# A change to a kernel

A Trainium2 kernel in Tile for eight cores. Each change is traced through the code before it is run; then its result is given, and at the end why.

## The inputs

From the reference program:

~~~python
kernel_name = 'mk_seq_postln_d1_jaxref_r4_8d1ddb'
~~~

The reference program's inputs, by name, type and shape, before any split over the cores:

~~~text
L0_attn_x: bfloat16 [4, 1024, 512]
L0_attn_Wq: bfloat16 [512, 1024]
L0_attn_Wk: bfloat16 [512, 256]
L0_attn_Wv: bfloat16 [512, 256]
L0_attn_Wo: bfloat16 [1024, 512]
L0_attn_lambda_q1: bfloat16 [32]
L0_attn_lambda_k1: bfloat16 [32]
L0_attn_lambda_q2: bfloat16 [32]
L0_attn_lambda_k2: bfloat16 [32]
L0_attn_gn_w: bfloat16 [1024]
L0_attn_gn_b: bfloat16 [1024]
L0_ffn_W_up: bfloat16 [2048, 512]
L0_ffn_W_gate: bfloat16 [2048, 512]
L0_ffn_W_down: bfloat16 [512, 2048]
~~~

## The kernel

This version passes the check below.

~~~python
import math
import ml_dtypes
import numpy as np
import concourse.bass as bass
import concourse.tile as tile
from concourse import mybir
from concourse.replica_groups import PhysicalAddress, get_dma_mask_from_physical, logical_to_physical_core_id
BF = mybir.dt.bfloat16
F32 = mybir.dt.float32
I32 = mybir.dt.int32
ACT = mybir.ActivationFunctionType
ALU = mybir.AluOpType
AX = mybir.AxisListType
ENG = mybir.EngineType
GROUP = [list(range(8))]
T = 1024
SCALE = 1.0 / math.sqrt(32.0)
LIMIT = 70.0
def input_shard_spec():
    j = ("core_b", "hbm")
    r = ("core_a", "core_b", "hbm")
    return {
        "L0_attn_Wq": (None, j),
        "L0_attn_Wk": (None, j),
        "L0_attn_Wv": (None, j),
        "L0_attn_gn_w": (j,),
        "L0_attn_gn_b": (j,),
        "L0_ffn_W_up": (r, None),
        "L0_ffn_W_gate": (r, None),
        "L0_ffn_W_down": (None, r),
    }
def _tables():
    d = np.arange(128) % 32
    inv = 1.0 / 10000.0 ** ((d // 2) * 2 / 32.0)
    ang = inv[:, None] * np.arange(T)[None, :]
    cossin = np.concatenate([np.cos(ang), np.sin(ang)], axis=1)
    rot = np.zeros((128, 128), np.float32)
    for p in range(0, 128, 2):
        rot[p + 1, p] = -1.0
        rot[p, p + 1] = 1.0
    ident = np.eye(128, dtype=np.float32)
    blk = np.kron(np.eye(2), np.ones((64, 64))).astype(np.float32) / 64.0
    heads = np.kron(np.eye(4), np.ones((32, 1)))
    sel = np.zeros((128, 3, 12), np.float32)
    for n in range(3):
        sel[:, n, 4 * n : 4 * n + 4] = heads
    bf = ml_dtypes.bfloat16
    return cossin.astype(bf), np.concatenate([rot, ident, sel.reshape(128, 36)], axis=1).astype(bf), blk
class Slots:
    def tile(self, *a, **k):
        return self.pool.tile(*a, **k)
class Two:
    def __init__(self, pool):
        self.pool, self.order, self.held = pool, ["m0", "m1"], set()
        self.used, self.step = {}, 0
    def free(self):
        for t in self.order:
            if t not in self.held:
                return t, self.used.get(t) == self.step
        return None, True
    def tile(self, shape, dtype, tag=None, name=None, hold=False):
        t, _ = self.free()
        self.order.remove(t)
        self.order.append(t)
        self.used[t] = self.step
        if hold:
            self.held.add(t)
        tile = self.pool.tile(shape, dtype, tag=t, name=name)
        self.last = t
        return tile
    def close(self, t):
        self.held.discard(t)
        self.used[t] = self.step
def kernel(tc, ins, outs):
    nc = tc.nc
    x = ins["L0_attn_x"]
    out = outs[0]
    cossin_np, rotid_np, blk_np = _tables()
    cs_d = nc.inline_tensor(cossin_np, name="cs_tab")
    ri_d = nc.inline_tensor(rotid_np, name="ri_tab")
    bo_d = nc.inline_tensor(blk_np, name="bo_tab")
    with (
        tc.tile_pool(name="const", bufs=1) as cp,
        tc.tile_pool(name="big", bufs=5) as bp,
        tc.tile_pool(name="work", bufs=2) as wp,
        tc.tile_pool(name="psM", bufs=1, space=bass.MemoryType.PSUM) as psM_,
        tc.manual_schedule(engines={ENG.PE, ENG.Activation, ENG.Pool, ENG.DVE}),
    ):
        pid = nc.sync.partition_id()
        psS = Slots()
        psM = Two(psM_)
        xt = [bp.tile([128, 8, 512], BF, tag="big", name=f"x{b}") for b in range(2)]
        xsrc = [x[bass.ds((pid // 4) * 2 + b, 1), :, :].rearrange("o (n p) d -> p (o n) d", p=128) for b in range(2)]
        cs_src = cs_d[:, :].rearrange("p (c t) -> p c t", c=2)
        rotid = cp.tile([128, 292], BF, name="rotid")
        rot = rotid[:, 0:128]
        ident = rotid[:, 128:256]
        sel = rotid[:, 256:292].rearrange("p (n m) -> p n m", n=3)
        wk1 = cp.tile([128, 4, 64], BF, name="wk1")
        wq = cp.tile([128, 4, 256], BF, name="wq")
        wv = cp.tile([128, 4, 64], BF, name="wv")
        cs = cp.tile([128, 2, T], BF, name="cs")
        wnat = bp.tile([128, 4, 1024], BF, tag="big", name="wnat")
        wu_n = wnat[:, 0, :].rearrange("p (n d) -> p n d", n=2)
        wg_n = wnat[:, 1, :].rearrange("p (n d) -> p n d", n=2)
        wd_n = wnat[:, 2, :].rearrange("p (n d) -> p n d", n=4)
        lam4 = cp.tile([128, 4, 32], BF, name="lam4")
        gnwb = cp.tile([128, 2, 2], BF, name="gnwb")
        bones = cp.tile([128, 128], F32, name="bones")
        wo = cp.tile([128, 8, 512], BF, name="wo")
        xres = cp.tile([128, 4, 512], BF, name="xres")
        nc.scalar.dma_start(out=rotid[:], in_=ri_d[:, :])
        nc.scalar.dma_start(out=wk1[:], in_=ins["L0_attn_Wk"][:, :].rearrange("(k p) f -> p k f", p=128))
        nc.scalar.dma_start(out=wq[:], in_=ins["L0_attn_Wq"][:, :].rearrange("(k p) f -> p k f", p=128))
        def load_x(b, n0):
            for n in range(n0, n0 + 4, 2):
                nc.sync.dma_start(out=xt[b][:, n : n + 2, :], in_=xsrc[b][:, n : n + 2, :])
        load_x(0, 0)
        nc.sync.dma_start(out=cs[:, :, 0:512], in_=cs_src[:, :, 0:512])
        nc.sync.dma_start(out=wv[:], in_=ins["L0_attn_Wv"][:, :].rearrange("(k p) f -> p k f", p=128))
        load_x(0, 4)
        nc.sync.dma_start(out=cs[:, :, 512:T], in_=cs_src[:, :, 512:T])
        for n, k in enumerate(("q1", "k1", "q2", "k2")):
            nc.sync.dma_start(out=lam4[:, n, :], in_=ins["L0_attn_lambda_" + k][None, :].to_broadcast([128, 32]))
        nc.sync.dma_start(out=wu_n, in_=ins["L0_ffn_W_up"][:, :].rearrange("(n p) d -> p n d", p=128))
        nc.sync.dma_start(out=wg_n, in_=ins["L0_ffn_W_gate"][:, :].rearrange("(n p) d -> p n d", p=128))
        nc.sync.dma_start(out=wd_n, in_=ins["L0_ffn_W_down"][:, :].rearrange("(n p) e -> p n e", p=128))
        load_x(1, 0)
        load_x(1, 4)
        nc.sync.dma_start(out=gnwb[:, 0, :], in_=ins["L0_attn_gn_w"][:].rearrange("(b p) -> p b", p=128))
        nc.sync.dma_start(out=gnwb[:, 1, :], in_=ins["L0_attn_gn_b"][:].rearrange("(b p) -> p b", p=128))
        nc.sync.dma_start(out=bones[:], in_=bo_d[:, :])
        nc.sync.dma_start(out=wo[:], in_=ins["L0_attn_Wo"][:, :].rearrange("(k p) d -> p k d", p=128))
        nc.sync.dma_start(out=xres[:], in_=x[:, bass.ds(pid * 128, 128), :].rearrange("b p d -> p b d"))
        warm = cp.tile([128, 512], BF, name="warm")
        nc.vector.memset(warm[:], 0.0)
        vaug = [cp.tile([128, 8, 65], BF, name=f"va{b}") for b in range(2)]
        neghalf = cp.tile([128, 2], F32, name="neghalf")
        nc.gpsimd.memset(neghalf[:], -0.5)
        for b in range(2):
            nc.gpsimd.memset(vaug[b][:, :, 64:65], 1.0)
        onesf = cp.tile([128, 128], F32, name="onesf")
        nc.gpsimd.memset(onesf[:], 1.0 / (2048 * 512))
        tri = cp.tile([128, 128], BF, name="tri")
        nc.gpsimd.memset(tri[:], 1.0)
        nc.gpsimd.affine_select(out=tri[:], in_=tri[:], pattern=[[1, 128]], compare_op=ALU.is_ge, fill=0.0, base=0, channel_multiplier=-1)
        ones12 = cp.tile([12, 128], F32, name="ones12")
        nc.gpsimd.memset(ones12[:], 1.0)
        wk = cp.tile([128, 4, 2, 64], BF, name="wk")
        for c in range(2):
            nc.vector.tensor_copy(out=wk[:, :, c, :], in_=wk1[:])
        qk = [cp.tile([128, 3, T], BF, name=f"qr{b}") for b in range(2)]
        OTs = [bp.tile([128, 2, T], BF, tag="OT", bufs=2, name=f"OT{b}") for b in range(2)]
        peak = [cp.tile([12, 2], F32, name=f"peak{b}") for b in range(2)]
        keys = [cp.tile([128, T], BF, name="keys0")[:], cs[:, 0, :]]
        flags = [cp.tile([1, 1], I32, name=f"flag{b}") for b in range(2)]
        class Project:
            def __init__(self, b):
                self.b = b
                self.xT = bp.tile([128, 4, T], BF, tag="big", name=f"xT{b}")
                self.state = {}
            def xpose(self, n, act=False):
                b = self.b
                pt = psM.tile([128, 2, 4, 128], BF, tag="m", name=f"pt{b}_{n}")
                for a in range(2):
                    for k in range(4):
                        nc.tensor.transpose(pt[:, a, k, :], xt[b][:, n + a, k * 128 : (k + 1) * 128], ident)
                dst = self.xT[:, :, n * 128 : (n + 2) * 128].rearrange("p k (a c) -> p a k c", a=2)
                if act:
                    nc.scalar.copy(out=dst, in_=pt[:])
                else:
                    nc.vector.tensor_copy(out=dst, in_=pt[:])
            def proj(self, h, blk, dense=False):
                b = self.b
                if dense:
                    pp = psS.tile([128, 2, 512], F32, tag="S", name=f"pp{b}{h}{blk}")
                    dst, rdst = pp[:, 0, :], pp[:, 1, :]
                else:
                    pp = psM.tile([128, 512], F32, tag="m", name=f"pp{b}{h}{blk}")
                    dst, rdst = pp[:], None
                for k in range(4):
                    w = wk[:, k, :, :] if blk == 2 else wq[:, k, blk * 128 : (blk + 1) * 128]
                    nc.tensor.matmul(dst, lhsT=w, rhs=self.xT[:, k, h * 512 : (h + 1) * 512], start=(k == 0), stop=(k == 3))
                qs = wp.tile([128, 512], BF, tag="qs", bufs=3, name=f"qs{b}{h}{blk}")
                if dense:
                    nc.scalar.copy(out=qs[:], in_=dst)
                else:
                    nc.vector.tensor_copy(out=qs[:], in_=dst)
                t1 = wp.tile([128, 512], BF, tag="t1", name=f"t1{b}{h}{blk}")
                eng = nc.vector if blk == 2 and dense else nc.gpsimd
                eng.tensor_tensor(out=t1[:], in0=qs[:], in1=cs[:, 0, h * 512 : h * 512 + 512], op=ALU.mult)
                sq = self.squares(h)[:, blk, :]
                if dense and blk == 1:
                    nc.scalar.activation(out=sq, in_=qs[:], func=ACT.Square)
                else:
                    nc.vector.tensor_tensor(out=sq, in0=qs[:], in1=qs[:], op=ALU.mult)
                self.state[h, blk] = (qs, t1, rdst)
            def rope(self, h, blk):
                b, qr = self.b, qk[self.b]
                qs, t1, pr = self.state.pop((h, blk))
                if pr is None:
                    prt = psM.tile([128, 512], F32, tag="m", name=f"pr{b}{h}{blk}")
                    pr = prt[:]
                nc.tensor.matmul(pr, lhsT=rot, rhs=qs[:], start=True, stop=True)
                t2 = wp.tile([128, 512], BF, tag="t2", name=f"t2{b}{h}{blk}")
                nc.vector.tensor_tensor(out=t2[:], in0=pr, in1=cs[:, 1, h * 512 : h * 512 + 512], op=ALU.mult)
                nc.vector.tensor_tensor(out=qr[:, blk, h * 512 : (h + 1) * 512], in0=t1[:], in1=t2[:], op=ALU.add)
            def squares(self, h):
                return OTs[1 if self.b else h][:].rearrange("p a (c t) -> p (a c) t", c=2)
            def norms(self, h):
                b = self.b
                pn = psM.tile([12, 512], F32, tag="m", name=f"pn{b}{h}")
                for n in range(3):
                    nc.tensor.matmul(pn[:], lhsT=sel[:, n, :], rhs=self.squares(h)[:, n, :], start=(n == 0), stop=(n == 2))
                nc.vector.tensor_reduce(out=peak[b][:, h : h + 1], in_=pn[:], axis=AX.X, op=ALU.max)
            def suspects(self):
                b = self.b
                self.bad = bad = cp.tile([12, 2], F32, name=f"bad{b}")
                nc.vector.tensor_scalar(out=bad[:], in0=peak[b][:], scalar1=LIMIT / SCALE, scalar2=None, op0=ALU.is_gt)
            def verdict(self):
                b = self.b
                pb = psM.tile([128, 2], F32, tag="m", name=f"pb{b}")
                nc.tensor.matmul(pb[:], lhsT=ones12[:], rhs=self.bad[:], start=True, stop=True)
                tot = cp.tile([128, 1], F32, name=f"tot{b}")
                nc.vector.tensor_reduce(out=tot[:], in_=pb[:], axis=AX.X, op=ALU.add)
                good = cp.tile([128, 1], F32, name=f"good{b}")
                nc.vector.tensor_scalar(out=good[:], in0=tot[:], scalar1=0.5, scalar2=None, op0=ALU.is_lt)
                nc.vector.tensor_scalar(out=keys[b], in0=qk[b][:, 2, :], scalar1=good[:, 0:1], scalar2=None, op0=ALU.mult)
                nc.vector.tensor_copy(out=flags[b][:], in_=tot[0:1, :])
            def vproj(self, h):
                b = self.b
                pv = psM.tile([128, 4, 64], F32, tag="m", name=f"pv{b}{h}")
                for n in range(4):
                    for k in range(4):
                        nc.tensor.matmul(pv[:, n, :], lhsT=self.xT[:, k, (4 * h + n) * 128 : (4 * h + n + 1) * 128], rhs=wv[:, k, :], start=(n == 0 and k == 0), stop=(k == 3), skip_group_check=True)
                nc.vector.tensor_copy(out=vaug[b][:, 4 * h : 4 * h + 4, 0:64], in_=pv[:])
            def dense(self):
                if self.b == 0:
                    self.xpose(0)
                    self.xpose(2, act=True)
                self.proj(0, 2, True)
                self.proj(0, 0, True)
                self.rope(0, 2)
                self.xpose(4)
                if self.b == 1:
                    P0.suspects()
                self.proj(0, 1, True)
                self.rope(0, 0)
                self.xpose(6, act=True)
                if self.b == 1:
                    P0.verdict()
                self.vproj(0)
                self.rope(0, 1)
                self.norms(0)
                if self.b == 1:
                    return
                self.proj(1, 2, True)
                self.proj(1, 0, True)
                self.rope(1, 2)
                P1.xpose(0)
                ternary_abs(0)
                self.proj(1, 1, True)
                self.rope(1, 0)
                P1.xpose(2, act=True)
                ternary_abs(1)
                self.vproj(1)
                self.rope(1, 1)
                self.norms(1)
                ternary_abs(2)
            def half_units(self, h):
                u = [lambda: self.vproj(h)]
                for blk in (2, 0, 1):
                    u += [lambda blk=blk: self.proj(h, blk), lambda blk=blk: self.rope(h, blk)]
                return u
        W = {}
        W["part"] = cp.tile([128, 3], F32, name="wpart")
        def ternary_abs(n):
            nc.scalar.activation(out=wnat[:, 3, :], in_=wnat[:, n, :], func=ACT.Abs, accum_out=W["part"][:, n : n + 1])
        def ternary_gather():
            allp = cp.tile([128, 8, 3], F32, name="allp")
            with tc.collective(replica_groups=GROUP, shared_outs=[allp[:]], sems=1) as cc:
                (s0,) = cc.sems
                inc = cc.remote_dma_broadcast_einops(allp[:], W["part"][:], remote_sem=s0, repeat="R p f -> S p R f")
                cc.wait_inc(s0, inc, acquire=[allp[:]])
            W["allp"] = allp
        def ternary_scale():
            tot = cp.tile([128, 3], F32, name="wtot")
            nc.vector.tensor_reduce(out=tot[:], in_=W["allp"][:].rearrange("p r f -> p f r"), axis=AX.X, op=ALU.add)
            pw = psM.tile([128, 512], F32, tag="m", name="pw")
            nc.tensor.matmul(pw[:, 0:3], lhsT=onesf[:], rhs=tot[:], start=True, stop=True)
            sc = cp.tile([128, 3], F32, name="wsc")
            nc.vector.tensor_scalar(out=sc[:], in0=pw[:, 0:3], scalar1=1e-8, scalar2=None, op0=ALU.add)
            th = cp.tile([128, 2, 3], F32, name="wth")
            nc.vector.tensor_scalar(out=th[:, 0, :], in0=sc[:], scalar1=0.5, scalar2=None, op0=ALU.mult)
            nc.vector.tensor_scalar(out=th[:, 1, :], in0=sc[:], scalar1=-0.5, scalar2=None, op0=ALU.mult)
            ssum = cp.tile([128, 1], F32, name="ssum")
            nc.vector.tensor_tensor(out=ssum[:], in0=sc[:, 1:2], in1=sc[:, 2:3], op=ALU.mult)
            nc.vector.tensor_tensor(out=ssum[:], in0=ssum[:], in1=th[:, 0, 0:1], op=ALU.mult)
            W["th"], W["ssum"] = th, ssum
            W["wsend"] = bp.tile([128, 3072], BF, tag="big", name="wsend")
        def ternary_quant(n, half):
            sl = slice(half * 512, half * 512 + 512)
            w, c, th = wnat[:, n, sl], wnat[:, 3, sl], W["th"]
            nc.vector.tensor_scalar(out=c, in0=w, scalar1=th[:, 0, n : n + 1], scalar2=None, op0=ALU.is_gt)
            nc.vector.tensor_scalar(out=w, in0=w, scalar1=th[:, 1, n : n + 1], scalar2=-1.0, op0=ALU.is_ge, op1=ALU.add)
            nc.gpsimd.tensor_tensor(out=w, in0=w, in1=c, op=ALU.add)
        def ternary_pose(n):
            tq = wnat[:, n, :]
            na, nb = (2, 4) if n < 2 else (4, 2)
            ws = W["wsend"][:, n * 1024 : (n + 1) * 1024].rearrange("p (k a c) -> p a k c", k=nb, a=na)
            pt = psM.tile([128, na, nb, 128], BF, tag="m", name=f"wtp{n}")
            for i in range(na):
                for k in range(nb):
                    s = (i * nb + k) * 128
                    nc.tensor.transpose(pt[:, i, k, :], tq[:, s : s + 128], ident)
            nc.vector.tensor_copy(out=ws, in_=pt[:])
        def ternary_send():
            wall = cp.tile([128, 8, 3072], BF, name="wall")
            with tc.collective(replica_groups=GROUP, shared_outs=[wall[:]], sems=1) as cc:
                (s0,) = cc.sems
                inc = cc.remote_dma_broadcast_einops(wall[:], W["wsend"][:], remote_sem=s0, repeat="R p f -> S p R f")
                cc.wait_inc(s0, inc, acquire=[wall[:]])
            W["wall"] = wall
        bst = [cp.tile([128, 2, 4, 6], F32, name=f"bst{b}") for b in range(2)]
        rls = [cp.tile([128, 16, 4], F32, name=f"rl{b}") for b in range(2)]
        Os = {}
        late, lazy = [], []
        seen = [set(), set()]
        quads = []
        for b in range(2):
            for i in range(7, 3, -1):
                for blk in range(2):
                    for ii in (i, 7 - i):
                        quads += [(b, ii, blk, j) for j in range(ii + 1)]
        quartets = [quads[n : n + 4] for n in range(0, len(quads), 4)]
        NS = len(quads) // 3
        HALF = NS // 2
        LAG = 2
        Stile, etile, accs = {}, {}, {}
        def scores(u, warmup=False):
            S = psS.tile([128, 3, 4, 128], F32, tag="S", name=f"S{u}")
            if warmup:
                nc.tensor.matmul(S[:, 0, :, :].rearrange("p q t -> p (q t)"), lhsT=warm[:, 0:128], rhs=warm[:], start=True, stop=True)
            for q in range(4):
                for s in range(3):
                    k, rg = divmod(3 * u + s, 4)
                    b, i, blk, j = quartets[k][q]
                    qr = qk[b]
                    ps = slice(rg * 32, rg * 32 + 32)
                    nc.tensor.matmul(
                        S[:, s, q, :],
                        lhsT=keys[b][ps, j * 128 : (j + 1) * 128],
                        rhs=qr[ps, blk, i * 128 : (i + 1) * 128],
                        start=True, stop=True, skip_group_check=True,
                    )
            Stile[u] = S
        def exps(u):
            e = wp.tile([128, 3, 4, 128], BF, tag="e", bufs=5, name=f"e{u}")
            nc.scalar.activation(out=e[:].rearrange("p s q t -> p (s q t)"), in_=Stile.pop(u)[:].rearrange("p s q t -> p (s q t)"), func=ACT.Exp, scale=SCALE)
            etile[u] = e
        def mask(u):
            for k in range(3 * u // 4, (3 * u + 2) // 4 + 1):
                s0, s1 = max(4 * k - 3 * u, 0), min(4 * k + 4 - 3 * u, 3)
                for q, (b, i, blk, j) in enumerate(quartets[k]):
                    if j == i:
                        dg = etile[u][:, s0:s1, q, :]
                        nc.vector.tensor_tensor(out=dg, in0=dg, in1=tri[:, None, :].to_broadcast([128, s1 - s0, 128]), op=ALU.mult)
        def av(n, step):
            k, q = divmod(n, 4)
            b, i, blk, j = quartets[k][q]
            if j == 0:
                t, busy = psM.free()
                if t is None or (busy and ready(n) >= step - LAG):
                    return False
                accs[b, i, blk] = psM.tile([128, 4, 65], F32, hold=True, name=f"acc{b}{i}{blk}"), psM.last
            acc, t = accs[b, i, blk]
            for m in range(4):
                u, s = divmod(4 * k + m, 3)
                nc.tensor.matmul(
                    acc[:, m, :], lhsT=etile[u][:, s, q, :], rhs=vaug[b][:, j, :],
                    start=(j == 0 and m == 0), stop=(j == i), skip_group_check=True,
                )
            if j == i:
                psM.close(t)
                finish_block(b, i, blk, acc)
                if blk == 1:
                    late.append((step + 2, b, lambda: transpose_O(b, i)))
            return True
        def ready(n):
            return (4 * (n // 4) + 3) // 3
        def finish_block(b, i, blk, acc):
            if blk == 0:
                Os[b, i] = wp.tile([128, 2, 128], BF, tag="O", bufs=4, name=f"O{b}{i}")
            O = Os[b, i]
            rl = rls[b][:, 2 * i + blk, :]
            ac = wp.tile([128, 4, 65], F32, tag="ac", bufs=4, name=f"ac{b}{i}{blk}")
            nc.vector.tensor_copy(out=ac[:], in_=acc[:])
            nc.vector.reciprocal(out=rl, in_=ac[:, :, 64])
            cf = wp.tile([128, 4], F32, tag="cf", bufs=4, name=f"cf{b}{i}{blk}")
            nc.vector.tensor_tensor(out=cf[:], in0=rl, in1=lamrow[:], op=ALU.mult)
            nrm = wp.tile([128, 2, 2, 64], F32, tag="nrm", bufs=3, name=f"nrm{b}{i}{blk}")
            nc.gpsimd.tensor_tensor(out=nrm[:].rearrange("p a m f -> p (a m) f"), in0=ac[:, :, 0:64], in1=cf[:, :, None].to_broadcast([128, 4, 64]), op=ALU.mult)
            nc.gpsimd.tensor_tensor(out=O[:, blk, :].rearrange("p (a f) -> p a f", a=2), in0=nrm[:, :, 0, :], in1=nrm[:, :, 1, :], op=ALU.add)
        def transpose_O(b, i):
            O, OT = Os.pop((b, i)), OTs[b]
            po = psM.tile([128, 2, 128], BF, tag="m", name=f"po{b}{i}")
            for blk in range(2):
                nc.tensor.transpose(po[:, blk, :], O[:, blk, :], ident)
            nc.vector.tensor_copy(out=OT[:, :, i * 128 : (i + 1) * 128], in_=po[:])
            seen[b].add(i)
            q = i // 2
            if 2 * q in seen[b] and 2 * q + 1 in seen[b]:
                for blk in range(2):
                    lazy.append(lambda blk=blk: nc.vector.bn_stats(out=bst[b][:, blk, q, :], in_=OT[:, blk, q * 256 : (q + 1) * 256]))
        def guard(b):
            flag = flags[b]
            rv = nc.values_load(flag[0:1, 0:1], skip_runtime_bounds_check_because="only compared with zero")
            with tc.If(rv > 0):
                exact_attention(b)
        def exact_attention(b):
            qr, va, OT = qk[b], vaug[b], OTs[b]
            qflat = qr[:].rearrange("p c t -> p (c t)")
            OTflat = OT[:].rearrange("p c t -> p (c t)")
            sx = bp.tile([128, T], F32, tag="big", name=f"xs{b}")
            xe = bp.tile([128, 2, T], BF, tag="big", name=f"xe{b}")
            msk = bp.tile([128, 2 * T], F32, tag="big", name=f"xk{b}")
            mx = wp.tile([128, 1], F32, tag="xm", bufs=1, name=f"xm{b}")
            rl = wp.tile([128, 4], F32, tag="xrl", bufs=1, name=f"xrl{b}")
            nrm = wp.tile([128, 2, 2, 64], F32, tag="nrm", bufs=3, name=f"xn{b}")
            O = wp.tile([128, 128], BF, tag="xO", bufs=1, name=f"xO{b}")
            qsel = wp.tile([128, 128], BF, tag="xq", bufs=1, name=f"xq{b}")
            nc.gpsimd.memset(msk[:], 0.0)
            nc.gpsimd.affine_select(out=msk[:], in_=msk[:], pattern=[[-1, 2 * T]], compare_op=ALU.is_ge, fill=-3.0e38, base=T, channel_multiplier=1)
            with tc.For_i(0, 2) as blk:
                with tc.For_i(0, 8) as i:
                    acc = psM.tile([128, 4, 65], F32, hold=True, name=f"xacc{b}")
                    tacc = psM.last
                    nc.vector.tensor_copy(out=qsel[:], in_=qflat[:, bass.ds(blk * T + i * 128, 128)])
                    for rg in range(4):
                        ps = slice(rg * 32, rg * 32 + 32)
                        for h in range(2):
                            Sx = psM.tile([128, 512], F32, tag="m", name=f"xS{b}{rg}{h}")
                            nc.tensor.matmul(Sx[:], lhsT=qsel[ps, :], rhs=qr[ps, 2, h * 512 : (h + 1) * 512], start=True, stop=True)
                            nc.vector.tensor_tensor(out=sx[:, h * 512 : (h + 1) * 512], in0=Sx[:], in1=msk[:, bass.ds(T - i * 128 + h * 512, 512)], op=ALU.add)
                        nc.vector.tensor_reduce(out=mx[:], in_=sx[:], axis=AX.X, op=ALU.max)
                        nc.vector.tensor_scalar(out=sx[:], in0=sx[:], scalar1=mx[:, 0:1], scalar2=None, op0=ALU.subtract)
                        nc.scalar.activation(out=xe[:, 0, :], in_=sx[:], func=ACT.Exp, scale=SCALE)
                        pt = psM.tile([128, 8, 128], BF, tag="m", name=f"xp{b}{rg}")
                        for j in range(8):
                            nc.tensor.transpose(pt[:, j, :], xe[:, 0, j * 128 : (j + 1) * 128], ident)
                        nc.vector.tensor_copy(out=xe[:, 1, :], in_=pt[:].rearrange("p a b -> p (a b)"))
                        for j in range(8):
                            nc.tensor.matmul(acc[:, rg, :], lhsT=xe[:, 1, j * 128 : (j + 1) * 128], rhs=va[:, j, :], start=(rg == 0 and j == 0), stop=(j == 7), skip_group_check=True)
                    nc.vector.reciprocal(out=rl[:], in_=acc[:, :, 64])
                    nc.vector.tensor_tensor(out=nrm[:].rearrange("p a m f -> p (a m) f"), in0=acc[:, :, 0:64], in1=rl[:, :, None].to_broadcast([128, 4, 64]), op=ALU.mult)
                    nc.vector.scalar_tensor_tensor(
                        out=O[:].rearrange("p (a f) -> p a f", a=2),
                        in0=nrm[:, :, 1, :], scalar=nlam[:, 0:1], in1=nrm[:, :, 0, :], op0=ALU.mult, op1=ALU.add,
                    )
                    psM.close(tacc)
                    po = psM.tile([128, 128], BF, tag="m", name=f"xpo{b}")
                    nc.tensor.transpose(po[:], O[:], ident)
                    nc.vector.tensor_copy(out=OTflat[:, bass.ds(blk * T + i * 128, 128)], in_=po[:])
            for q in range(4):
                for blk in range(2):
                    nc.vector.bn_stats(out=bst[b][:, blk, q, :], in_=OT[:, blk, q * 256 : (q + 1) * 256])
        def group_norm_a(b):
            mv = cp.tile([128, 2, 2], F32, name=f"mv{b}")
            for blk in range(2):
                nc.vector.bn_aggr(out=mv[:, blk, :], in_=bst[b][:, blk, :, :].rearrange("p a b -> p (a b)"))
            sq = cp.tile([128, 2, 1], F32, name=f"sq{b}")
            nc.vector.tensor_tensor(out=sq[:], in0=mv[:, :, 0:1], in1=mv[:, :, 0:1], op=ALU.mult)
            nc.vector.tensor_tensor(out=mv[:, :, 1:2], in0=mv[:, :, 1:2], in1=sq[:], op=ALU.add)
            W["mv", b] = mv
        def group_norm_b(b):
            mv, OT = W["mv", b], OTs[b]
            pg = psM.tile([128, 512], F32, tag="m", name=f"pg{b}")
            nc.tensor.matmul(pg[:, 0:4], lhsT=bones[:], rhs=mv[:].rearrange("p a b -> p (a b)"), start=True, stop=True)
            gs = cp.tile([128, 2, 2], F32, name=f"gs{b}")
            nc.vector.tensor_copy(out=gs[:].rearrange("p a b -> p (a b)"), in_=pg[:, 0:4])
            gv = cp.tile([128, 2], F32, name=f"gv{b}")
            nc.vector.tensor_tensor(out=gv[:], in0=gs[:, :, 0], in1=gs[:, :, 0], op=ALU.mult)
            nc.vector.tensor_tensor(out=gv[:], in0=gs[:, :, 1], in1=gv[:], op=ALU.subtract)
            nc.vector.tensor_scalar(out=gv[:], in0=gv[:], scalar1=1e-5, scalar2=None, op0=ALU.add)
            nc.gpsimd.tensor_tensor(out=gv[:], in0=gv[:], in1=neghalf[:], op=ALU.pow)
            ga = cp.tile([128, 2], F32, name=f"ga{b}")
            nc.vector.tensor_tensor(out=ga[:], in0=gv[:], in1=gn08[:, 0, :], op=ALU.mult)
            gc = cp.tile([128, 2], F32, name=f"gc{b}")
            nc.vector.tensor_tensor(out=gc[:], in0=gs[:, :, 0], in1=ga[:], op=ALU.mult)
            nc.vector.tensor_tensor(out=gc[:], in0=gn08[:, 1, :], in1=gc[:], op=ALU.subtract)
            snd = bp.tile([128, 8, 256], BF, tag="snd", bufs=1, name=f"snd{b}")
            for blk in range(2):
                nc.vector.tensor_scalar(
                    out=snd[:, :, blk * 128 : (blk + 1) * 128],
                    in0=OT[:, blk, :].rearrange("p (r t) -> p r t", r=8),
                    scalar1=ga[:, blk : blk + 1], scalar2=gc[:, blk : blk + 1], op0=ALU.mult, op1=ALU.add,
                )
            W["snd", b] = snd
        def norm_send(b):
            snd = W["snd", b]
            rcv = cp.tile([128, 8, 256], BF, name=f"rcv{b}")
            col = tc.collective(replica_groups=GROUP, shared_outs=[rcv[:]], sems=1)
            cc = col.__enter__()
            (s0,) = cc.sems
            inc = cc.remote_dma_broadcast_einops(rcv[:], snd[:], remote_sem=s0, rearrange="R p S f -> S p R f")
            rcvs[b] = rcv
            def arrive():
                cc.wait_inc(s0, inc, acquire=[rcv[:]])
                col.__exit__(None, None, None)
            return arrive
        rcvs = {}
        def layernorm(u, o, nm):
            st = wp.tile([128, 6], F32, tag="lnst", bufs=3, name=f"lnst{nm}")
            nc.vector.bn_stats(out=st[:], in_=u)
            mv = wp.tile([128, 2], F32, tag="lnmv", bufs=3, name=f"lnmv{nm}")
            nc.vector.bn_aggr(out=mv[:], in_=st[:])
            rs = wp.tile([128, 1], F32, tag="lnrs", bufs=3, name=f"lnrs{nm}")
            nc.vector.tensor_scalar(out=rs[:], in0=mv[:, 1:2], scalar1=1e-5, scalar2=None, op0=ALU.add)
            nc.gpsimd.tensor_tensor(out=rs[:], in0=rs[:], in1=neghalf[:, 0:1], op=ALU.pow)
            return lambda: nc.vector.tensor_scalar(out=o, in0=u, scalar1=mv[:, 0:1], scalar2=rs[:, 0:1], op0=ALU.subtract, op1=ALU.mult)
        class Ffn:
            open, ln = False, None
            def __init__(self, b):
                self.b = b
                self.x1 = cp.tile([128, 2, 512], BF, name=f"x1{b}")
                self.x1T = cp.tile([128, 4, 256], BF, name=f"x1T{b}")
                self.hid = None
                self.y2 = cp.tile([128, 2, 512], BF, name=f"y2{b}")
                self.oall = {}
            def wo(self, g, k0, n):
                b, rcv = self.b, rcvs[self.b]
                if k0 == 0:
                    self.py, self.tpy = psM.tile([128, 512], F32, hold=True, name=f"py{b}{g}"), psM.last
                py, self.open = self.py, k0 + n < 8
                for k in range(k0, k0 + n):
                    s, blk = g * 4 + k // 2, k % 2
                    nc.tensor.matmul(py[:], lhsT=rcv[:, s, blk * 128 : (blk + 1) * 128], rhs=wo[:, k, :], start=(k == 0), stop=(k == 7))
                if not self.open:
                    psM.close(self.tpy)
                    u = wp.tile([128, 512], F32, tag="u", bufs=2, name=f"u{b}{g}")
                    nc.vector.tensor_tensor(out=u[:], in0=py[:], in1=xres[:, 2 * g + b, :], op=ALU.add)
                    self.ln = layernorm(u[:], self.x1[:, g, :], f"a{b}{g}")
            def norm(self):
                ln, self.ln = self.ln, None
                ln()
            def pose(self, g):
                b = self.b
                pool, tag = (psM, "m") if b == 0 else (psS, "S")
                pt = pool.tile([128, 4, 128], BF, tag=tag, name=f"px{b}{g}")
                for k in range(4):
                    nc.tensor.transpose(pt[:, k, :], self.x1[:, g, k * 128 : (k + 1) * 128], ident)
                nc.vector.tensor_copy(out=self.x1T[:, :, g * 128 : (g + 1) * 128], in_=pt[:])
            def expert(self, r):
                b, wall, th_ = self.b, W["wall"], W["th"]
                if self.hid is None:
                    self.hid = bp.tile([128, 16, 256], BF, tag="big", name=f"hid{b}")
                pu = psS.tile([128, 2, 512], F32, tag="S", name=f"pu{b}{r}")
                for w in range(2):
                    for q in range(2):
                        for k in range(4):
                            o = w * 1024 + k * 256 + q * 128
                            nc.tensor.matmul(
                                pu[:, w, q * 256 : (q + 1) * 256], lhsT=wall[:, r, o : o + 128], rhs=self.x1T[:, k, :],
                                start=(k == 0 and q == 0), stop=(k == 3), skip_group_check=True,
                            )
                def evac():
                    th = wp.tile([128, 512], F32, tag="th", name=f"th{b}{r}")
                    nc.scalar.activation(out=th[:], in_=pu[:, 0, :], func=ACT.Tanh, scale=th_[:, 0, 0:1])
                    ug = wp.tile([128, 512], F32, tag="ug", name=f"ug{b}{r}")
                    nc.vector.scalar_tensor_tensor(out=ug[:], in0=th[:], scalar=1.0, in1=pu[:, 0, :], op0=ALU.add, op1=ALU.mult)
                    nc.vector.tensor_tensor(out=self.hid[:, 2 * r : 2 * r + 2, :].rearrange("p a t -> p (a t)"), in0=ug[:], in1=pu[:, 1, :], op=ALU.mult)
                return evac
            def down(self, g):
                b, wall = self.b, W["wall"]
                self.pd = psM.tile([128, 512], F32, tag="m", name=f"pd{b}{g}")
                for k in range(16):
                    nc.tensor.matmul(self.pd[:], lhsT=self.hid[:, k, g * 128 : (g + 1) * 128], rhs=wall[:, k // 2, 2048 + (k % 2) * 512 : 2048 + (k % 2) * 512 + 512], start=(k == 0), stop=(k == 15))
            def rest(self, g):
                b = self.b
                z = wp.tile([128, 512], F32, tag="u", bufs=2, name=f"z{b}{g}")
                nc.vector.scalar_tensor_tensor(out=z[:], in0=self.pd[:], scalar=W["ssum"][:, 0:1], in1=self.x1[:, g, :], op0=ALU.mult, op1=ALU.add)
                return layernorm(z[:], self.y2[:, g, :], f"b{b}{g}")
            def landing(self, g):
                self.oall[g] = bp.tile([128, 8, 512], BF, tag="big", name=f"oall{self.b}{g}")
                nc.gpsimd.memset(self.oall[g][:], 0.0)
            def send_out(self, cc, g):
                oall = self.oall[g]
                for arm in tc.SwitchCoreId([ENG.Pool], n=128):
                    rank = arm.logical % 8
                    first = arm.logical - rank
                    dst = PhysicalAddress.from_phys(logical_to_physical_core_id(first))
                    def mask(r):
                        return get_dma_mask_from_physical(logical_to_physical_core_id(first + r), dst.phys)
                    if rank:
                        cc.remote_dma(oall[:, rank, :], self.y2[:, g, :], remote_sem=cc.sems[2 * g + rank // 4], pid=dst.pnc, routing_id=dst.rid, dma_engine_mask=mask(rank))
                    else:
                        if g == 0:
                            cc.wait_entry_barrier(synchronizes=[oall[:]])
                        for h, (r0, r1) in enumerate(((1, 4), (4, 8))):
                            inc = sum(mask(r).bit_count() for r in range(r0, r1))
                            cc.wait_inc(cc.sems[2 * g + h], inc, acquire=[oall[:, r0:r1, :]])
                rows = out[2 * g + self.b, :, :].rearrange("(r p) d -> p r d", p=128)
                nc.sync.dma_start(out=rows[:, 0, :], in_=self.y2[:, g, :])
                for r0, r1 in ((1, 4), (4, 8)):
                    nc.sync.dma_start(out=rows[:, r0:r1, :], in_=oall[:, r0:r1, :])
            def gather_out(self, g):
                oall = bp.tile([128, 8, 512], BF, tag="big", name=f"oall{self.b}{g}")
                col = tc.collective(replica_groups=GROUP, shared_outs=[oall[:]], sems=1)
                cc = col.__enter__()
                (s0,) = cc.sems
                inc = cc.remote_dma_broadcast_einops(oall[:], self.y2[:, g, :], remote_sem=s0, repeat="R p f -> S p R f")
                def store():
                    cc.wait_inc(s0, inc, acquire=[oall[:]])
                    col.__exit__(None, None, None)
                    nc.sync.dma_start(out=out[2 * g + self.b, :, :].rearrange("(r p) d -> p r d", p=128), in_=oall[:])
                return store
        with tc.tile_pool(name="psA", bufs=3, space=bass.MemoryType.PSUM) as psS.pool:
            pwarm = psS.tile([128, 2, 512], F32, tag="S", name="pwarm")
            for n in range(10):
                nc.tensor.matmul(pwarm[:, n % 2, :], lhsT=warm[:, 0:128], rhs=warm[:], start=True, stop=True)
            P0, P1 = Project(0), Project(1)
            P0.dense()
            P1.dense()
        lprod = cp.tile([128, 2, 32], F32, name="lprod")
        lsum = cp.tile([128, 2], F32, name="lsum")
        lexp = cp.tile([128, 2], F32, name="lexp")
        nlam = cp.tile([128, 1], F32, name="nlam")
        lamrow = cp.tile([128, 4], F32, name="lamrow")
        gn08 = cp.tile([128, 2, 2], F32, name="gn08")
        def lambdas():
            nc.vector.tensor_tensor(out=lprod[:], in0=lam4[:, 0:4:2, :], in1=lam4[:, 1:4:2, :], op=ALU.mult)
            nc.vector.tensor_reduce(out=lsum[:], in_=lprod[:], axis=AX.X, op=ALU.add)
            nc.scalar.activation(out=lexp[:], in_=lsum[:], func=ACT.Exp)
            nc.vector.tensor_tensor(out=nlam[:], in0=lexp[:, 1:2], in1=lexp[:, 0:1], op=ALU.subtract)
            nc.vector.tensor_scalar(out=nlam[:], in0=nlam[:], scalar1=-0.2, scalar2=None, op0=ALU.add)
            nc.vector.memset(lamrow[:], 1.0)
            nc.vector.tensor_copy(out=lamrow[:, 1:4:2], in_=nlam[:].to_broadcast([128, 2]))
        ffn0, ffn1 = Ffn(0), Ffn(1)
        fill, early = [], P1.half_units(1) + [lambda: P1.norms(1), lambda: (P1.suspects(), P1.verdict())]
        tern = [(7, ternary_scale)] + [(12 + 3 * n, lambda n=n: ternary_pose(n)) for n in range(3)]
        arrive = [None, None]
        NQ = len(quads)
        GATE = NQ // 2 + 8
        def pop(u):
            bank, busy = psM.free()
            if ffn0.ln and not ffn0.open:
                ffn0.norm()
            if fill and ffn0.open:
                fill.pop(0)()
            elif not bank:
                return False
            elif early:
                early.pop(0)()
            elif late and late[0][0] <= u - (3 if busy else 0):
                late.pop(0)[2]()
            elif busy:
                return False
            elif tern and tern[0][0] <= u:
                tern.pop(0)[1]()
            elif fill:
                fill.pop(0)()
            else:
                return False
            return True
        with tc.tile_pool(name="psB", bufs=2, space=bass.MemoryType.PSUM) as psS.pool:
            scores(0)
            n = u = 0
            stage, t0, filled = 0, 0, False
            while n < NQ:
                psM.step = u
                if u < NS:
                    exps(u)
                if u + 1 < NS:
                    scores(u + 1, not filled and u >= 2)
                if u == 0:
                    lambdas()
                    ternary_gather()
                filled = pop(u)
                m = 0
                while n < NQ and m < 5 and ready(n) <= u - LAG and not (n == GATE and stage < 2) and av(n, u):
                    n += 1
                    m += 1
                if 9 <= u < 15:
                    ternary_quant((u - 9) // 2, (u - 9) % 2)
                if u >= 20 and not tern and "wall" not in W:
                    ternary_send()
                if u == 21:
                    nc.vector.tensor_scalar(out=gn08[:], in0=gnwb[:], scalar1=0.8, scalar2=None, op0=ALU.mult)
                if stage == 0 and n == GATE and not (late and late[0][1] == 0):
                    while lazy:
                        lazy.pop(0)()
                    guard(0)
                    group_norm_a(0)
                    stage, t0 = 2, u
                elif stage == 2 and psM.free()[0]:
                    group_norm_b(0)
                    stage = 3
                elif stage == 3:
                    arrive[0] = norm_send(0)
                    stage, t0 = 4, u
                elif stage == 4 and u == t0 + 5:
                    arrive[0]()
                    for g in range(2):
                        fill += [lambda g=g, k0=k0: ffn0.wo(g, k0, 3 if k0 < 6 else 2) for k0 in (0, 3, 6)]
                    fill += [lambda: ffn0.pose(0), lambda: ffn0.pose(1)]
                if 1 <= u <= NS:
                    mask(u - 1)
                if lazy:
                    lazy.pop(0)()
                u += 1
            while fill or ffn0.ln:
                if ffn0.ln and not ffn0.open:
                    ffn0.norm()
                if fill:
                    fill.pop(0)()
        with tc.tile_pool(name="psC", bufs=3, space=bass.MemoryType.PSUM) as psS.pool:
            experts = [lambda r=r: ffn0.expert(r) for r in range(8)]
            evacs = []
            def more():
                if experts:
                    evacs.append(experts.pop(0)())
                while evacs:
                    evacs.pop(0)()
            evacs.append(experts.pop(0)())
            while late:
                late.pop(0)[2]()
            more()
            while lazy:
                lazy.pop(0)()
            guard(1)
            evacs.append(experts.pop(0)())
            group_norm_a(1)
            evacs.pop(0)()
            evacs.append(experts.pop(0)())
            group_norm_b(1)
            arrive[1] = norm_send(1)
            more()
            while experts:
                more()
            ffn0.down(0)
            z0 = ffn0.rest(0)
            arrive[1]()
            ffn1.wo(0, 0, 8)
            z0()
            n0, ffn1.ln = ffn1.ln, None
            ffn1.wo(1, 0, 8)
            n0()
            ffn0.down(1)
            ffn1.norm()
            ffn1.pose(0)
            ffn1.pose(1)
            ffn0.rest(1)()
            ffn0.gather_out(0)()
            ffn0.gather_out(1)()
            for r in range(8):
                ffn1.expert(r)()
                if r in (3, 4):
                    ffn1.landing(r - 3)
            with tc.collective(replica_groups=GROUP, shared_outs=[ffn1.oall[g][:] for g in range(2)], sems=4) as cc:
                for g in range(2):
                    ffn1.down(g)
                    ffn1.rest(g)()
                    ffn1.send_out(cc, g)
~~~

## The check

Each version is built for the chip and then run in the instruction-level simulator with its race detector on. The run must end, and the outputs must be finite and agree with the reference within bounds. A version can fail by a data race, a semaphore race, a deadlock, NaN or inf, wrong values, a read of memory that it has not written, or a refusal by the build. The simulator fills memory that was never written with NaN and refuses most reads of bytes that still belong to an earlier tile. Tile gives a tile its slot at its first write; tiles of one tag take their slots in the order in which the code first writes them, while other ready work may be reordered; a deadlock over slots is found when the kernel is built.

## Change 1, to the kernel above

~~~diff
--- before.py
+++ after.py
@@ -14,7 +14,7 @@
 ENG = mybir.EngineType
 GROUP = [list(range(8))]
 T = 1024
-SCALE = 1.0 / math.sqrt(32.0)
+SCALE = 64.0 / math.sqrt(32.0)
 LIMIT = 70.0
 def input_shard_spec():
     j = ("core_b", "hbm")
~~~

### Trace

1. The diff has one hunk: `SCALE = 1.0 / math.sqrt(32.0)` becomes `SCALE = 64.0 / math.sqrt(32.0)`, from about 0.1768 to about 11.314. No buffer, PSUM bank, semaphore, pool tag, shape or index is altered. The users are `exps` (`func=ACT.Exp, scale=SCALE`), `suspects` (`scalar1=LIMIT / SCALE`) and `exact_attention` (`func=ACT.Exp, scale=SCALE`).

2. Legality. Each use is a Python float passed as an immediate, in the same operand position as before. The Trainium skill's ScalarE page says an ACTIVATE computes `func(scale * in + bias)` with scale as an immediate or a pointer, so 11.314 is legal. Nothing changes in build, slots or space.

3. Does anything else compensate for the factor? `wq`, `wk1` and `wk` hold the loaded weights unscaled. `proj` copies `dst` to `qs` unscaled and multiplies `qs` by cos, and `rope` multiplies the rotated product by sin, both from `_tables`, whose values are at most 1. `scores` multiplies `keys[b]` by `qr`, with `keys` equal to `qk[b][:, 2, :]` times 0 or 1. So S is the plain dot product over 32 elements, and 1/sqrt(32) was the whole softmax temperature. No factor 1/64 appears on this path, so the logits of the softmax grow 64 times.

4. Does the fast path overflow? `norms` sums squares per head through `sel`, and `peak` holds the maximum squared norm. `suspects` compares it with 70/SCALE: about 396 before, about 6.19 now. By Cauchy-Schwarz, |S| is at most the larger of the squared norms, so an unflagged batch has SCALE*S at most about 70, and exp(70) is near 2.5e30, which fits bf16 and fp32. In a flagged batch `good` is 0, `keys[b]` becomes zeros, and every exponential is 1. Both ways the fast path stays finite (bf16 rounding adds only a small excess).

5. Which branch runs now? A 32-element head of squared norm above 6.19 needs an rms of only 0.44, so ordinary projections likely set `tot` above 0.5. Then `flags[b]` is positive, and `tc.If(rv > 0)` enters `exact_attention`. The draw's magnitudes are not printed, so this is likely, not certain.

6. Can the exact branch give NaN? `msk` is filled with -3.0e38 above the diagonal. The slice starts at `T - i * 128 + h * 512`: i=0, h=0 gives 1024; i=4, h=0 gives 512; i=7, h=1 gives 640; i=0, h=1 gives 1536 through 2047, within 2048. `sx` then holds about -3.0e38 in masked places, and subtracting `mx` leaves that finite.

   In the Exp, -3.0e38 * 11.314 is about -3.4e39, beyond fp32, so the inner product is -inf; formerly it was -5.3e37. The Trainium skill's ScalarE page gives exp of -Inf as 0, after the affine. The value written to `xe` is 0, so no NaN arises. The largest element of each row has exponent 0 and exp 1, so the denominator in `acc[:, :, 64]` is at least about 1 and `reciprocal` is finite.

7. Does the branch bring unordered access or an unwritten read? `sx` is written in two halves before the reduce, `xe[:, 0, :]` by the Exp, `xe[:, 1, :]` by the copy, `O` and `qsel` each trip. `nlam` is written by `lambdas()` at u=0, before `guard(0)`. `bst[b]` is rewritten for q 0 to 3 and both blocks before `group_norm_a`. These are Tile tiles, whose dependencies Tile orders. No wait count of a collective depends on the branch, so cores may differ in it. Closed.

8. Do the values survive the factor? Either branch computes softmax(64 * qk/sqrt(32)). Take two logits that differ by 0.5 in the correct scale: the weight ratio is 1.65, and now e^32, so rows become close to one-hot. The guard only protects range; it uses the same SCALE in its exact Exp, so it does not restore the temperature.

   Could normalisation hide it? `group_norm_b` removes a mean and variance per 64-channel group over T tokens, not the per-token pattern. It also brings the altered attention output to unit size before `Ffn.wo` adds it to `xres`. Thus the difference reaches `layernorm`, the experts and `out`. Nearly equal scores could hide it, but a group-normalised output would still show them.

9. Ranking. The certain fault is the softmax temperature of step 3, met in both attention branches and carried to the output by step 8. The -inf inside the Exp argument is a minor possibility of a different report, but its stored result is 0. Races, hangs and build refusals have no support. The forecast is a finished run with finite outputs that disagree with the reference.

Verdict before the run: it gives wrong values (chance of passing: 3 in 100).

### Result

The version produced NaN or inf.

~~~text
concourse.bass_interp.WorkerFailure: Worker process crashed during simulation: 1 (exit code 1), 2 (exit code 1), 3 (exit code 1), 4 (exit code 1), 5 (exit code 1), 6 (exit code 1), 7 (exit code 1), 8 (exit code 1)
Worker 1 raised bass_rust.NonfiniteError: dt.float32@xs0_1679_set:[[1024, 128], [1, 1024]]_scaled_and_biased has 122816 nonfinite elements, 93.701171875%
(The other workers' errors are in this exception's `raised`, and on stderr.)
~~~

## Why change 1 failed

Another version passed the same check. Against the failing version:

~~~diff
--- before.py
+++ after.py
@@ -14,7 +14,7 @@
 ENG = mybir.EngineType
 GROUP = [list(range(8))]
 T = 1024
-SCALE = 64.0 / math.sqrt(32.0)
+SCALE = 1.0 / math.sqrt(32.0)
 LIMIT = 70.0
 def input_shard_spec():
     j = ("core_b", "hbm")
@@ -181,7 +181,7 @@
                 for k in range(4):
                     w = wk[:, k, :, :] if blk == 2 else wq[:, k, blk * 128 : (blk + 1) * 128]
                     nc.tensor.matmul(dst, lhsT=w, rhs=self.xT[:, k, h * 512 : (h + 1) * 512], start=(k == 0), stop=(k == 3))
-                qs = wp.tile([128, 512], BF, tag="qs", bufs=3, name=f"qs{b}{h}{blk}")
+                qs = wp.tile([128, 512], BF, tag="qs", bufs=4, name=f"qs{b}{h}{blk}")
                 if dense:
                     nc.scalar.copy(out=qs[:], in_=dst)
                 else:
@@ -430,7 +430,7 @@
             O = wp.tile([128, 128], BF, tag="xO", bufs=1, name=f"xO{b}")
             qsel = wp.tile([128, 128], BF, tag="xq", bufs=1, name=f"xq{b}")
             nc.gpsimd.memset(msk[:], 0.0)
-            nc.gpsimd.affine_select(out=msk[:], in_=msk[:], pattern=[[-1, 2 * T]], compare_op=ALU.is_ge, fill=-3.0e38, base=T, channel_multiplier=1)
+            nc.gpsimd.affine_select(out=msk[:], in_=msk[:], pattern=[[-1, 2 * T]], compare_op=ALU.is_ge, fill=-1.0e37, base=T, channel_multiplier=1)
             with tc.For_i(0, 2) as blk:
                 with tc.For_i(0, 8) as i:
                     acc = psM.tile([128, 4, 65], F32, hold=True, name=f"xacc{b}")
~~~

The message names the biased input of the Exp on `xs0`, batch 0's `sx` in `exact_attention`. So the guard branch ran: `LIMIT / SCALE` fell from about 396 to about 6.19.

`msk` holds `fill=-3.0e38` where `base=T, channel_multiplier=1` makes 1024 + p - f negative. At i = 0 the slice starts at 1024, so row p has 1023 - p masked columns. Over 128 rows that is 130944 - 8128 = 122816, the reported count, out of 131072 (93.701171875%). Subtracting `mx` keeps them finite, but `scale=SCALE` of 11.314 gives about -3.4e39, past the fp32 limit near 3.4e38: -inf. The rule, from the message, is that this scaled and biased intermediate must be finite.

`SCALE = 1.0 / math.sqrt(32.0)` cures it: the product, should the branch still run, is -5.3e37, and the original kernel with the old fill passed. `fill=-1.0e37` also removes the overflow at either scale (about -1.13e38 at 11.314), but alone it would leave the softmax 64 times too sharp, and likely wrong values (not run).

On a chip only the checker objects to this -inf, because the Trainium skill's page "ScalarE: Activation LUTs" gives exp of -Inf as 0 after the affine, which is the right masked weight; the wrong temperature is a separate fault.

The trace in hindsight. Step 6 went wrong. It reached the failing number, "about -3.4e39, beyond fp32, so the inner product is -inf", and then closed it because "The value written to `xe` is 0, so no NaN arises". It assumed that only stored results are examined, although the check lists NaN or inf as a failure and does not limit it to outputs. Step 9 then demoted the -inf to "a minor possibility" and wrongly forecast a finished run with finite outputs.

The printed code places that Exp early: `guard(0)` runs it on the first trip of both loops, long before any value reaches `out`, so a nonfinite stop precedes a comparison with the reference. Counting the masked columns at i = 0 gives 122816, every one overflowing.

Step 5 was right to call the branch likely; the message confirms it for batch 0. Step 8's 64-fold sharper softmax is a second fault that the stopped run did not test. The passing version does not have it, since it restores `SCALE`.

To carry over. When an activation's scale is raised, multiply it by the largest mask fill that reaches its input and compare with the fp32 limit; count an infinite inner product as a failure of this check even where the function maps it to a finite result.
